# Two-slot staging of the odd half in the inverse-W stage, with the vector engine's output step moved one channel later

A Trainium2 kernel in raw Bass, reviewed for correctness before it was run.

## The reference

~~~python
import numpy as np
import jax
import jax.numpy as jnp
def _softmax(x, axis=-1):
    return jax.nn.softmax(x, axis=axis)
def _gelu(x):
    return jax.nn.gelu(x, approximate=True)
def _silu(x):
    return jax.nn.silu(x)
def _sigmoid(x):
    return jax.nn.sigmoid(x)
def _layernorm(x, axis=-1, eps=1e-5):
    m = jnp.mean(x, axis=axis, keepdims=True)
    v = jnp.var(x, axis=axis, keepdims=True)
    return (x - m) / jnp.sqrt(v + eps)
def _scatter_add(tgt, idx, src, axis=0):
    return tgt.at[idx].add(src)
def _segment_sum(src, seg, n):
    return jax.ops.segment_sum(src, seg, n)
kernel_name = 'mk_conv_seq_d1_conv_nhwc768_943412'
def setup_inputs(seed: int = 0):
    np.random.seed(seed)
    _w = jnp.asarray
    def _rec_inputs():
        import jax
        import jax.numpy as jnp
        _gk = jax.random.key(seed)
        x = -4.65e-05 + 0.9999 * jax.random.normal(jax.random.fold_in(_gk, 1), (2, 128, 256, 768), jnp.float32)
        return x
    x = _rec_inputs()
    def _L0_conv_setup():
        import jax, jax.numpy as jnp
        import numpy as np
        DIM = 768
        N_BLOCKS = 8
        BLOCK = DIM // N_BLOCKS
        HIDDEN = BLOCK * 1
        LAMBDA = 0.01
        def _softshrink(x, lam):
            return jnp.sign(x) * jnp.maximum(jnp.abs(x) - lam, 0.0)
        key = jax.random.key(seed)
        ks = jax.random.split(key, 5)
        B, H, W = (2, 128, 256)
        x = jax.random.normal(ks[0], (B, H, W, DIM), dtype=jnp.float32)
        std = 0.02
        w1r = std * jax.random.truncated_normal(ks[1], -2.0, 2.0, (N_BLOCKS, BLOCK, HIDDEN), jnp.float32)
        w1i = std * jax.random.truncated_normal(ks[2], -2.0, 2.0, (N_BLOCKS, BLOCK, HIDDEN), jnp.float32)
        w2r = std * jax.random.truncated_normal(ks[3], -2.0, 2.0, (N_BLOCKS, HIDDEN, BLOCK), jnp.float32)
        w2i = std * jax.random.truncated_normal(ks[4], -2.0, 2.0, (N_BLOCKS, HIDDEN, BLOCK), jnp.float32)
        b1r = jnp.zeros((N_BLOCKS, HIDDEN), jnp.float32)
        b1i = jnp.zeros((N_BLOCKS, HIDDEN), jnp.float32)
        b2r = jnp.zeros((N_BLOCKS, BLOCK), jnp.float32)
        b2i = jnp.zeros((N_BLOCKS, BLOCK), jnp.float32)
        return {'x': x, 'w1r': w1r, 'w1i': w1i, 'b1r': b1r, 'b1i': b1i, 'w2r': w2r, 'w2i': w2i, 'b2r': b2r, 'b2i': b2i}
    _L0_conv_all = _L0_conv_setup()
    _L0_conv_in = {k: v for k, v in _L0_conv_all.items() if k in ('w1r', 'w1i', 'b1r', 'b1i', 'w2r', 'w2i', 'b2r', 'b2i', )}
    del _L0_conv_all
    return {
        "x": x,
        "L0_conv_w1r": _L0_conv_in["w1r"],
        "L0_conv_w1i": _L0_conv_in["w1i"],
        "L0_conv_b1r": _L0_conv_in["b1r"],
        "L0_conv_b1i": _L0_conv_in["b1i"],
        "L0_conv_w2r": _L0_conv_in["w2r"],
        "L0_conv_w2i": _L0_conv_in["w2i"],
        "L0_conv_b2r": _L0_conv_in["b2r"],
        "L0_conv_b2i": _L0_conv_in["b2i"],
    }
def reference(x, L0_conv_w1r, L0_conv_w1i, L0_conv_b1r, L0_conv_b1i, L0_conv_w2r, L0_conv_w2i, L0_conv_b2r, L0_conv_b2i):
    import jax
    import jax.numpy as jnp
    def _L0_conv_ref(x, w1r, w1i, b1r, b1i, w2r, w2i, b2r, b2i):
        import jax, jax.numpy as jnp
        import numpy as np
        DIM = 768
        N_BLOCKS = 8
        BLOCK = DIM // N_BLOCKS
        HIDDEN = BLOCK * 1
        LAMBDA = 0.01
        def _softshrink(x, lam):
            return jnp.sign(x) * jnp.maximum(jnp.abs(x) - lam, 0.0)
        B, H, W, D = x.shape
        residual = x
        xf = jnp.fft.rfft2(x, axes=(1, 2), norm='ortho')
        xf = xf.reshape(B, H, W // 2 + 1, N_BLOCKS, BLOCK)
        xr, xi = (jnp.real(xf), jnp.imag(xf))
        o1r = jnp.einsum('bhwns,nse->bhwne', xr, w1r) - jnp.einsum('bhwns,nse->bhwne', xi, w1i) + b1r
        o1i = jnp.einsum('bhwns,nse->bhwne', xr, w1i) + jnp.einsum('bhwns,nse->bhwne', xi, w1r) + b1i
        o1r = jax.nn.relu(o1r)
        o1i = jax.nn.relu(o1i)
        o2r = jnp.einsum('bhwne,nes->bhwns', o1r, w2r) - jnp.einsum('bhwne,nes->bhwns', o1i, w2i) + b2r
        o2i = jnp.einsum('bhwne,nes->bhwns', o1r, w2i) + jnp.einsum('bhwne,nes->bhwns', o1i, w2r) + b2i
        o2r = _softshrink(o2r, LAMBDA)
        o2i = _softshrink(o2i, LAMBDA)
        xc = (o2r + 1j * o2i).reshape(B, H, W // 2 + 1, D)
        out = jnp.fft.irfft2(xc, s=(H, W), axes=(1, 2), norm='ortho')
        return out + residual
    def _gn(v, G=32, eps=1e-5):
        B_, H_, W_, C_ = v.shape
        g = v.reshape(B_, H_, W_, G, C_ // G)
        m = jnp.mean(g, axis=(1, 2, 4), keepdims=True)
        s = jnp.var(g, axis=(1, 2, 4), keepdims=True)
        return ((g - m) / jnp.sqrt(s + eps)).reshape(v.shape)
    def _ln_c(v, eps=1e-6):
        m = jnp.mean(v, axis=-1, keepdims=True)
        s = jnp.var(v, axis=-1, keepdims=True)
        return (v - m) / jnp.sqrt(s + eps)
    def _ln_t(v, eps=1e-5):
        m = jnp.mean(v, axis=-1, keepdims=True)
        s = jnp.var(v, axis=-1, keepdims=True)
        return (v - m) / jnp.sqrt(s + eps)
    def _to_tokens(v):
        B_, H_, W_, C_ = v.shape
        return v.reshape(B_, H_ * W_, C_)
    def _from_tokens(t, like):
        return t.reshape(like.shape)
    x = _L0_conv_ref(x, L0_conv_w1r, L0_conv_w1i, L0_conv_b1r, L0_conv_b1i, L0_conv_w2r, L0_conv_w2i, L0_conv_b2r, L0_conv_b2i)
    return x
_drawn_inputs = setup_inputs
def setup_inputs(seed=0):
    import zlib
    import numpy as np
    out = dict(_drawn_inputs(seed))
    spreads = {'L0_conv_b1r': (0.0, 0.522),
     'L0_conv_b1i': (0.0, 0.521),
     'L0_conv_b2r': (0.0, 0.1),
     'L0_conv_b2i': (0.0, 0.1)}
    factors = {}
    for name, (base, spread) in spreads.items():
        noise = np.random.default_rng([zlib.crc32(name.encode()), seed]).standard_normal(out[name].shape)
        drawn = base * np.exp(spread * noise) if base else spread * noise
        out[name] = jnp.asarray(drawn.astype(out[name].dtype))
    for name, factor in factors.items():
        out[name] = (out[name] * factor).astype(out[name].dtype)
    return out
~~~

## The kernel before

This version passed the check below.

~~~python
from contextlib import ExitStack
import concourse.bass as bass
import numpy as np
from concourse import mybir
from concourse.alu_op_type import AluOpType as ALU
F32 = mybir.dt.float32
ACT = mybir.ActivationFunctionType
B, H, W, D = 2, 128, 256, 768
NB = 8
C = D // NB
WH = W // 2
K = H // 2 + 1
KM = H - K
NP = WH // 2
T = 2 * NP + 1
UNITS = B * NB
LAMBDA = 0.01
GROUPS = 8
LAG = 4
BIAS = 2
SLOTS = 2
def dft_constants():
    h = np.arange(H)[:, None]
    w = np.arange(WH)[:, None]
    k = np.arange(K)[None, :]
    kw = np.concatenate([2 * np.arange(NP) + 1, 2 * np.arange(NP), [WH]])
    angle = 2 * np.pi * ((w * kw[None, :]) % W) / W
    a = np.stack([np.cos(angle), -np.sin(angle)], axis=2) / np.sqrt(W)
    a[:, -1, 1] = 0.0
    a = a.reshape(WH, 2 * T)
    angle = 2 * np.pi * ((h * k) % H) / H
    s, c = np.sin(angle) / np.sqrt(H), np.cos(angle) / np.sqrt(H)
    s[:, K - 1] = 0.0
    hf = np.concatenate([s, c, -s], axis=1)
    kh = np.concatenate([np.arange(K), -np.arange(1, KM + 1)])[:, None]
    angle = 2 * np.pi * ((kh * h.T) % H) / H
    hi = np.concatenate([np.cos(angle), np.sin(angle)], axis=1) / np.sqrt(H)
    wt = np.arange(WH)[None, :]
    def row(kw, im):
        angle = 2 * np.pi * ((kw * wt) % W) / W
        twice = 1.0 if kw in (0, WH) else 2.0
        return (-np.sin(angle) if im else np.cos(angle)) * twice / np.sqrt(W)
    odd = [row(2 * j + 1, im) for j in range(NP) for im in (0, 1)]
    even = [row(0, 0)] + [row(2 * j, im) for j in range(1, NP) for im in (1, 0)] + [row(WH, 0)]
    wi = np.concatenate([np.concatenate(odd), np.concatenate(even)], axis=1)
    every = np.concatenate([a, hf, hi, wi], axis=1)
    return np.ascontiguousarray(every, dtype=np.float32)
A0, HF0 = 0, 2 * T
HI0 = HF0 + 3 * K
WI0 = HI0 + 2 * H
NCONST = WI0 + 2 * WH
def build(nc, x, w1r, w1i, b1r, b1i, w2r, w2i, b2r, b2i, consts, out):
    xv = x.rearrange("b h (j w) (n c) -> b n w h j c", j=2, c=C)
    ov = out.rearrange("b h (j w) (n c) -> b n w h j c", j=2, c=C)
    with ExitStack() as ctx:
        def sb(name, shape):
            return ctx.enter_context(nc.sbuf_tensor(name, shape, F32))
        def sem(name):
            return ctx.enter_context(nc.semaphore(name))
        X = sb("X", [128, H, 2, C])
        YZ = sb("YZ", [128, 2 * T, C])
        const = sb("const", [128, NCONST])
        w1 = sb("w1", [C, 3, C])
        w2 = sb("w2", [C + 1, 3, C])
        b1 = sb("b1", [C, 2])
        work = sb("work", [128, 2312])
        def piece(at, *shape):
            n = int(np.prod(shape))
            v = work[:, at:at + n]
            names = "abc"[:len(shape)]
            return v.rearrange(f"p ({' '.join(names)}) -> p {' '.join(names)}", **dict(zip(names, shape)))
        Xs = piece(0, SLOTS, 2, H)
        o1 = piece(512, SLOTS, 2, H)
        Yr = piece(1024, SLOTS, 2, C)
        PiS = piece(1408, SLOTS, 2 * K)
        res = piece(1928, SLOTS, 2, C)
        A1 = piece(0, SLOTS, 2, H)
        A2 = piece(512, SLOTS, 2, H)
        fold = piece(1024, SLOTS, 2, H)
        G = piece(1536, SLOTS, 2 * H)
        Os = work[:, 2048:2048 + H]
        psum = [ctx.enter_context(nc.psum_tensor(f"ps{i}", [128, 512], F32)) for i in range(8)]
        P = psum[0:2]
        M1 = psum[2:4]
        M2 = psum[4:6]
        PA = psum[6:8]
        Acol = const[:, A0:A0 + 2 * T]
        SCS = const[:, HF0:HF0 + 3 * K]
        HIc = const[:, HI0:HI0 + H]
        HIs = const[:, HI0 + H:HI0 + 2 * H]
        WIo = const[:, WI0:WI0 + WH]
        WIe = const[:, WI0 + WH:WI0 + 2 * WH]
        def view(start, group, step, n):
            return bass.AP(tensor=YZ[:].tensor, offset=start * C,
                           ap=[[2 * T * C, 128], [group * C, 2], [step * C, n], [1, C]])
        Z_rows = view(0, 2 * NP + 1, 1, H)
        Z_im = view(1, 2 * NP - 1, 2, NP)
        Z_re = view(0, 2 * NP + 3, 2, NP)
        counted = {e: {n: sem(n) for n in names} for e, names in {
            "pe": ("h_done", "mix1_done", "mix2_done", "ih_done", "a_done", "iw_done"),
            "act": ("yr_ready", "pi_ready", "o1_ready", "g_ready", "y_ready", "odd_ready"),
            "dve": ("xs_ready", "clip_ready", "z_ready", "a12_ready", "out_ready"),
            "pool": ("fold_ready", "row_added", "last_added"),
        }.items()}
        (h_done, mix1_done, mix2_done, ih_done, a_done, iw_done) = counted["pe"].values()
        (yr_ready, pi_ready, o1_ready, g_ready, y_ready, odd_ready) = counted["act"].values()
        (xs_ready, clip_ready, z_ready, a12_ready, out_ready) = counted["dve"].values()
        (fold_ready, row_added, last_added) = counted["pool"].values()
        weights_ready = sem("weights_ready")
        pool_waits = sem("pool_waits")
        const_in = sem("const_in")
        weights_in = sem("weights_in")
        x_in = sem("x_in")
        res_in = [sem(f"res_in{i}") for i in range(SLOTS)]
        stored = [sem(f"stored{i}") for i in range(LAG)]
        WEIGHT_DMAS = 8
        def made(n):
            return n + 1 + BIAS
        def freed(n):
            return n - SLOTS + 1 + BIAS
        def x_loads(u):
            return 16 * (2 * GROUPS + H // 2 * (u - 1))
        block = ctx.enter_context(nc.Block())
        @block.sync
        def _(sp):
            def load_weights(n):
                for dst, src in ((w1[:, 0, :], w1r[n]), (w1[:, 1, :], w1i[n]),
                                 (w2[0:C, 1, :], w2r[n]), (w2[0:C, 2, :], w2i[n]),
                                 (b1[:, 0:1], b1r[n].rearrange("(c a) -> c a", a=1)),
                                 (b1[:, 1:2], b1i[n].rearrange("(c a) -> c a", a=1)),
                                 (w2[C:C + 1, 1, :], b2r[n].rearrange("(a c) -> a c", a=1)),
                                 (w2[C:C + 1, 2, :], b2i[n].rearrange("(a c) -> a c", a=1))):
                    sp.dma_start(dst, src).then_inc(weights_in, 16)
            def load_unit(b, n):
                for g in range(GROUPS):
                    rows = slice(g * H // GROUPS, (g + 1) * H // GROUPS)
                    sp.dma_start(X[:, rows], xv[b, n][:, rows]).then_inc(x_in, 16)
            def finish_unit(v, b, n, nxt):
                def turn(i, d, load=True, store=True, replace=True):
                    p = LAG * i + d
                    if load:
                        for r in range(SLOTS):
                            sp.wait_ge(row_added, freed(H * v + 2 * p + r))
                            sp.dma_start(res[:, r], xv[b, n][:, bass.ds(2 * p + r, 1)].rearrange(
                                "w h j c -> w (h j) c")).then_inc(res_in[r], 16)
                    if store:
                        sp.wait_ge(row_added, made(H * v + 2 * p - 1))
                        rows = bass.ds(2 * p - 2, 2)
                        sp.dma_start(ov[b, n][:, rows], X[:, rows]).then_inc(stored[(d - 1) % LAG], 16)
                    if replace:
                        sp.wait_ge(stored[d], 16 * (H // 2 // LAG * v + i))
                        rows = bass.ds(2 * p - 2 * LAG, 2)
                        sp.dma_start(X[:, rows], xv[nxt[0], nxt[1]][:, rows]).then_inc(x_in, 16)
                sp.wait_ge(out_ready, made(C * v + C - 1))
                for d in range(LAG):
                    turn(0, d, store=d > 0, replace=False)
                with sp.Fori(1, H // 2 // LAG) as i:
                    for d in range(LAG):
                        turn(i, d)
                for d in range(LAG):
                    turn(H // 2 // LAG, d, load=False, store=d == 0)
            def next_weights(u, n):
                sp.wait_ge(mix2_done, made(T * u + T - 1))
                load_weights(n)
            sp.dma_start(const[:], consts).then_inc(const_in, 16)
            load_unit(0, 0)
            load_weights(0)
            sp.wait_ge(fold_ready, made(C - 1))
            load_unit(1, 0)
            next_weights(0, 0)
            with sp.Fori(0, NB - 1) as k:
                finish_unit(2 * k, 0, k, (0, k + 1))
                next_weights(2 * k + 1, k + 1)
                finish_unit(2 * k + 1, 1, k, (1, k + 1))
                next_weights(2 * k + 2, k + 1)
            finish_unit(UNITS - 2, 0, NB - 1, (1, NB - 1))
            sp.wait_ge(last_added, made(C - 1))
            for g in range(GROUPS):
                rows = slice(g * H // GROUPS, (g + 1) * H // GROUPS)
                sp.dma_start(ov[1, NB - 1][:, rows], X[:, rows]).then_inc(stored[g % LAG], 16)
            for s in range(LAG):
                sp.wait_ge(stored[s], 16 * (H // 2 // LAG * (UNITS - 1) + GROUPS // LAG))
        @block.tensor
        def _(pe):
            def h_sums(u, t, slot):
                pe.wait_ge(yr_ready, made(T * u + t))
                pe.matmul(P[slot][0:C, 0:2 * K], Yr[:, slot, 0, :], SCS[:, K:3 * K], start=True, stop=True)
                pe.matmul(P[slot][0:C, 2 * K:4 * K], Yr[:, slot, 1, :], SCS[:, 0:2 * K],
                          start=True, stop=True).then_inc(h_done, 1)
            def mix1(u, t, slot):
                pe.wait_ge(xs_ready, made(T * u + t))
                m = M1[slot]
                pe.matmul(m[0:C, 0:H], w1[:, 0, :], Xs[0:C, slot, 0, :], start=True, stop=False)
                pe.matmul(m[0:C, 0:H], w1[:, 2, :], Xs[0:C, slot, 1, :], start=False, stop=True)
                pe.matmul(m[0:C, H:2 * H], w1[:, 1, :], Xs[0:C, slot, 0, :], start=True, stop=False)
                pe.matmul(m[0:C, H:2 * H], w1[:, 0, :], Xs[0:C, slot, 1, :],
                          start=False, stop=True).then_inc(mix1_done, 1)
            def mix2(u, t, slot):
                pe.wait_ge(o1_ready, made(T * u + t))
                m = M2[slot][:, 0:2 * C]
                pe.matmul(m, o1[0:C + 1, slot, 0, :], w2[:, 1:3, :], start=True, stop=False)
                pe.matmul(m, o1[0:C, slot, 1, :], w2[0:C, 0:2, :], start=False, stop=True).then_inc(mix2_done, 1)
            def phase1(u):
                if not (isinstance(u, int) and u == 0):
                    pe.wait_ge(out_ready, made(C * (u - 1) + C - 1))
                h_sums(u, 0, 0)
                h_sums(u, 1, 1)
                pe.wait_ge(weights_ready, u + 1)
                mix1(u, 0, 0)
                def pair(t):
                    for d in range(2):
                        pe.wait_ge(xs_ready, freed(T * u + t + d))
                        h_sums(u, t + d, d)
                        pe.wait_ge(o1_ready, freed(T * u + t + d - 1))
                        mix1(u, t + d - 1, 1 - d)
                        pe.wait_ge(z_ready, freed(T * u + t + d - 2))
                        mix2(u, t + d - 2, d)
                with pe.Fori(0, (NP - 1) // 3) as i:
                    for d in range(3):
                        pair(6 * i + 2 * d + 2)
                pe.wait_ge(xs_ready, freed(T * u + T - 1))
                h_sums(u, T - 1, 0)
                pe.wait_ge(o1_ready, freed(T * u + T - 2))
                mix1(u, T - 2, 1)
                pe.wait_ge(z_ready, freed(T * u + T - 3))
                mix2(u, T - 3, 0)
                pe.wait_ge(o1_ready, freed(T * u + T - 1))
                mix1(u, T - 1, 0)
                pe.wait_ge(z_ready, freed(T * u + T - 2))
                mix2(u, T - 2, 1)
                pe.wait_ge(z_ready, freed(T * u + T - 1))
                mix2(u, T - 1, 0)
            def ih(u, c, slot):
                pe.wait_ge(a12_ready, made(C * u + c))
                pe.wait_ge(g_ready, freed(C * u + c))
                for g in range(2):
                    p = P[slot][:, g * H:(g + 1) * H]
                    pe.matmul(p, A1[:, slot, g, :], HIc, start=True, stop=False)
                    last = pe.matmul(p, A2[:, slot, g, :], HIs, start=False, stop=True)
                last.then_inc(ih_done, 1)
            def a_forward(u, c, slot):
                pe.wait_ge(fold_ready, made(C * u + c))
                pe.wait_ge(y_ready, freed(C * u + c))
                pe.matmul(PA[slot][:, 0:H], fold[:, slot, 0, :], Acol[:, 0:H], start=True, stop=True)
                pe.matmul(PA[slot][:, H:2 * T], fold[:, slot, 1, :], Acol[:, H:2 * T],
                          start=True, stop=True).then_inc(a_done, 1)
            def iw(u, c, slot):
                pe.wait_ge(g_ready, made(C * u + c))
                pe.wait_ge(out_ready, freed(C * u + c))
                pe.matmul(M1[slot][:, 0:H], WIe, G[:, slot, H:2 * H], start=True, stop=True)
                pe.matmul(M1[slot][:, H:2 * H], WIo, G[:, slot, 0:H], start=True, stop=True).then_inc(iw_done, 1)
            def phase2(u, forward):
                def channel(c, slot, first=False):
                    ih(u, c, slot)
                    if forward:
                        a_forward(u + 1, c, slot)
                    if not first:
                        iw(u, c - 1, 1 - slot)
                channel(0, 0, first=True)
                channel(1, 1)
                for c in range(2, 6):
                    channel(c, c % 2)
                with pe.Fori(1, C // 6) as i:
                    for d in range(6):
                        channel(6 * i + d, d % 2)
                iw(u, C - 1, 1)
            for s in counted["pe"].values():
                pe.sem_inc(s, BIAS)
            pe.wait_ge(const_in, 16)
            with pe.Fori(0, C // 4) as i:
                for d in range(4):
                    a_forward(0, 4 * i + d, d % 2)
            phase1(0)
            phase2(0, True)
            with pe.Fori(1, UNITS - 1) as u:
                phase1(u)
                phase2(u, True)
            phase1(UNITS - 1)
            phase2(UNITS - 1, False)
        @block.scalar
        def _(act):
            Y = YZ[:].rearrange("p (k a) c -> p k a c", a=2)
            def copy_pi(u, t, slot):
                act.wait_ge(h_done, made(T * u + t))
                act.activation(PiS[0:C, slot], P[slot][0:C, 2 * K:4 * K], ACT.Copy).then_inc(pi_ready, 1)
            def relu(u, t, slot):
                act.wait_ge(mix1_done, made(T * u + t))
                act.activation(o1[0:C, slot, 0, :], M1[slot][0:C, 0:H], ACT.Relu, bias=b1[:, 0:1])
                act.activation(o1[0:C, slot, 1, :], M1[slot][0:C, H:2 * H], ACT.Relu,
                               bias=b1[:, 1:2]).then_inc(o1_ready, 1)
            def copy_yr(u, t, slot, k):
                act.activation(Yr[:, slot], Y[:, bass.ds(k, 1)].rearrange("p k a c -> p (k a) c"),
                               ACT.Copy).then_inc(yr_ready, 1)
            def phase1(u):
                act.wait_ge(y_ready, made(C * u + C - 1))
                copy_yr(u, 0, 0, 0)
                copy_yr(u, 1, 1, NP)
                copy_pi(u, 0, 0)
                def step(t, d, k):
                    if k is not None:
                        act.wait_ge(h_done, freed(T * u + t + 1))
                        copy_yr(u, t + 1, 1 - d, k)
                    act.wait_ge(xs_ready, freed(T * u + t))
                    copy_pi(u, t, d)
                    act.wait_ge(mix2_done, freed(T * u + t - 1))
                    relu(u, t - 1, 1 - d)
                step(1, 1, 1)
                with act.Fori(0, (NP - 2) // 2) as j:
                    for i in (2 * j + 1, 2 * j + 2):
                        step(2 * i, 0, NP + i)
                        step(2 * i + 1, 1, i + 1)
                step(T - 3, 0, 2 * NP - 1)
                step(T - 2, 1, 2 * NP)
                step(T - 1, 0, None)
                act.wait_ge(mix2_done, freed(T * u + T - 1))
                relu(u, T - 1, 0)
            def copy_y(u, c, slot):
                act.wait_ge(a_done, made(C * u + c))
                act.activation(YZ[:, :, bass.ds(c, 1)], PA[slot][:, 0:2 * T].rearrange("p (n a) -> p n a", a=1),
                               ACT.Copy).then_inc(y_ready, 1)
            def copy_g(u, c, slot):
                act.wait_ge(ih_done, made(C * u + c))
                act.wait_ge(iw_done, freed(C * u + c))
                act.activation(G[:, slot], P[slot][:, 0:2 * H], ACT.Copy).then_inc(g_ready, 1)
            def copy_odd(u, c, slot):
                act.wait_ge(iw_done, made(C * u + c))
                act.wait_ge(out_ready, made(C * u + c - 1))
                act.activation(Os, M1[slot][:, H:2 * H], ACT.Copy).then_inc(odd_ready, 1)
            def phase2(u, forward):
                act.wait_ge(row_added, H * u + BIAS)
                def channel(c, slot, first=False):
                    copy_g(u, c, slot)
                    if forward:
                        act.wait_ge(a12_ready, made(C * u + c))
                        copy_y(u + 1, c, slot)
                    if not first:
                        copy_odd(u, c - 1, 1 - slot)
                channel(0, 0, first=True)
                channel(1, 1)
                for c in range(2, 6):
                    channel(c, c % 2)
                with act.Fori(1, C // 6) as i:
                    for d in range(6):
                        channel(6 * i + d, d % 2)
                copy_odd(u, C - 1, 1)
            for s in counted["act"].values():
                act.sem_inc(s, BIAS)
            copy_y(0, 0, 0)
            copy_y(0, 1, 1)
            with act.Fori(1, C // 2) as i:
                copy_y(0, 2 * i, 0)
                copy_y(0, 2 * i + 1, 1)
            phase1(0)
            phase2(0, True)
            with act.Fori(1, UNITS - 1) as u:
                phase1(u)
                phase2(u, True)
            phase1(UNITS - 1)
            phase2(UNITS - 1, False)
        @block.vector
        def _(dve):
            def combine(u, t, slot):
                dve.wait_ge(pi_ready, made(T * u + t))
                pr, pi, xs = P[slot][0:C, 0:2 * K], PiS[0:C, slot], Xs[0:C, slot]
                dve.tensor_tensor(xs[:, :, 0:K], pr.rearrange("p (a k) -> p a k", a=2),
                                  pi.rearrange("p (a k) -> p a k", a=2), ALU.add)
                dve.tensor_tensor(xs[:, 0, K:H], pr[:, 1:1 + KM], pi[:, 1:1 + KM], ALU.subtract)
                dve.tensor_tensor(xs[:, 1, K:H], pi[:, K + 1:K + 1 + KM], pr[:, K + 1:K + 1 + KM],
                                  ALU.subtract).then_inc(xs_ready, 1)
            def clip(u, t, slot, m, z):
                dve.wait_ge(mix2_done, made(T * u + t))
                dve.tensor_scalar(z, m, LAMBDA, -LAMBDA, ALU.min, ALU.max).then_inc(clip_ready, 1)
            def shrink(u, t, slot, m, z):
                dve.wait_ge(clip_ready, made(T * u + t))
                dve.tensor_tensor(z, m, z, ALU.subtract).then_inc(z_ready, 1)
            def prepare(u):
                dve.wait_ge(weights_in, 16 * WEIGHT_DMAS * (u + 1))
                dve.tensor_scalar(w1[:, 2, :], w1[:, 1, :], -1.0, None, ALU.mult)
                dve.tensor_scalar(w2[0:C, 0, :], w2[0:C, 2, :], -1.0, None, ALU.mult)
                dve.memset(o1[C:C + 1, 0, 0, :], 1.0)
                dve.memset(o1[C:C + 1, 1, 0, :], 1.0).then_inc(weights_ready, 1)
            pairs = YZ[:].rearrange("p (k a) c -> p k a c", a=2)
            z_nyq = pairs[:, 2 * NP]
            mix2_out = [m[:, 0:2 * C].rearrange("p (a c) -> p a c", a=2) for m in M2]
            mix2_out_of = (mix2_out[0], mix2_out[1][:, ::-1])
            def z_of(j, d):
                return pairs[:, bass.ds(d * NP + j, 1)].rearrange("p k a c -> p (k a) c")
            def phase1(u):
                prepare(u)
                combine(u, 0, 0)
                combine(u, 1, 1)
                def step(t, i, d):
                    z = z_of(i - 1, d)
                    dve.wait_ge(mix1_done, freed(T * u + t))
                    combine(u, t, d)
                    clip(u, t - 2, d, mix2_out_of[d], z)
                    shrink(u, t - 2, d, mix2_out_of[d], z)
                with dve.Fori(0, (NP - 1) // 3) as j:
                    for d in range(3):
                        step(6 * j + 2 * d + 2, 3 * j + d + 1, 0)
                        step(6 * j + 2 * d + 3, 3 * j + d + 1, 1)
                step(T - 1, NP, 0)
                z = z_of(NP - 1, 1)
                clip(u, T - 2, 1, mix2_out_of[1], z)
                shrink(u, T - 2, 1, mix2_out_of[1], z)
                m = mix2_out[0]
                clip(u, T - 1, 0, m, z_nyq)
                dve.wait_ge(clip_ready, made(T * u + T - 1))
                dve.tensor_tensor(z_nyq[:, 0], m[:, 0], z_nyq[:, 0], ALU.subtract)
                dve.tensor_tensor(z_nyq[:, 1], z_nyq[:, 1], m[:, 1], ALU.subtract).then_inc(z_ready, 1)
            def gather(u, c, slot):
                def at(v, n):
                    return v[:, :, :, bass.ds(c, 1)].rearrange("p g n a -> p g (n a)")
                dve.tensor_copy(A1[:, slot], at(Z_rows, H))
                a2 = A2[:, slot].rearrange("p g (n a) -> p g n a", a=2)
                dve.tensor_scalar(a2[:, :, :, 0], at(Z_im, NP), -1.0, None, ALU.mult)
                dve.tensor_copy(a2[:, :, :, 1], at(Z_re, NP)).then_inc(a12_ready, 1)
            def write_out(u, c, slot, forward):
                if forward:
                    dve.wait_ge(fold_ready, made(C * (u + 1) + c))
                    place = [X[:, :, j, bass.ds(c, 1)].rearrange("p h a -> p (h a)") for j in (0, 1)]
                else:
                    dve.wait_ge(last_added, freed(c))
                    place = [fold[:, slot, j, :] for j in (0, 1)]
                dve.wait_ge(odd_ready, made(C * u + c))
                even = M1[slot][:, 0:H]
                dve.tensor_tensor(place[0], even, Os, ALU.add)
                dve.tensor_tensor(place[1], even, Os, ALU.subtract).then_inc(out_ready, 1)
            def phase2(u, forward):
                dve.wait_ge(z_ready, made(T * u + T - 1))
                gather(u, 0, 0)
                gather(u, 1, 1)
                def channel(c, slot):
                    dve.wait_ge(ih_done, freed(C * u + c))
                    gather(u, c, slot)
                    write_out(u, c - 2, slot, forward)
                for c in range(2, 6):
                    channel(c, c % 2)
                with dve.Fori(1, C // 6) as i:
                    for d in range(6):
                        channel(6 * i + d, d % 2)
                for c in (C - 2, C - 1):
                    write_out(u, c, c % 2, forward)
            def fold_first(c, slot):
                dve.wait_ge(a_done, freed(c))
                lo, hi = (X[:, :, j, bass.ds(c, 1)].rearrange("p h a -> p (h a)") for j in (0, 1))
                dve.tensor_tensor(fold[:, slot, 0, :], lo, hi, ALU.subtract)
                dve.tensor_tensor(fold[:, slot, 1, :], lo, hi, ALU.add).then_inc(fold_ready, 1)
            for s in counted["dve"].values():
                dve.sem_inc(s, BIAS)
            dve.wait_ge(x_in, 16 * GROUPS)
            with dve.Fori(0, C // 4) as i:
                for d in range(4):
                    fold_first(4 * i + d, d % 2)
            phase1(0)
            phase2(0, True)
            with dve.Fori(1, UNITS - 1) as u:
                phase1(u)
                phase2(u, True)
            phase1(UNITS - 1)
            phase2(UNITS - 1, False)
        @block.gpsimd
        def _(pool):
            def alone():
                pool.sem_inc(pool_waits, 1)
            def add_rows(v, i):
                for d in range(2):
                    pool.wait_ge(res_in[d], 16 * (NP * v + i + 1))
                    row = X[:, bass.ds(2 * i + d, 1)].rearrange("p h j c -> p (h j) c")
                    pool.tensor_tensor(row, row, res[:, d], ALU.add).then_inc(row_added, 1)
            def add_unit(v):
                with pool.Fori(0, NP // 2) as i:
                    add_rows(v, 2 * i)
                    add_rows(v, 2 * i + 1)
            def fold_channel(u, c, slot):
                pool.wait_ge(a_done, freed(C * u + c))
                lo, hi = (X[:, :, j, bass.ds(c, 1)].rearrange("p h a -> p (h a)") for j in (0, 1))
                pool.tensor_tensor(fold[:, slot, 0, :], lo, hi, ALU.subtract)
                pool.tensor_tensor(fold[:, slot, 1, :], lo, hi, ALU.add).then_inc(fold_ready, 1)
            def fold_unit(u):
                pool.wait_ge(xs_ready, made(T * (u - 1) + T - 1))
                alone()
                pool.wait_ge(x_in, x_loads(u))
                alone()
                with pool.Fori(0, C // 4) as i:
                    for d in range(4):
                        fold_channel(u, 4 * i + d, d % 2)
            def add_last(c, slot):
                pool.wait_ge(out_ready, made(C * (UNITS - 1) + c))
                for j in range(2):
                    xc = X[:, :, j, bass.ds(c, 1)].rearrange("p h a -> p (h a)")
                    last = pool.tensor_tensor(xc, xc, fold[:, slot, j, :], ALU.add)
                last.then_inc(last_added, 1)
            for s in counted["pool"].values():
                pool.sem_inc(s, BIAS)
            fold_unit(1)
            with pool.Fori(1, UNITS - 1) as u:
                add_unit(u - 1)
                fold_unit(u + 1)
            add_unit(UNITS - 2)
            pool.wait_ge(x_in, x_loads(UNITS))
            with pool.Fori(0, C // 4) as i:
                for d in range(4):
                    add_last(4 * i + d, d % 2)
def kernel(x, L0_conv_w1r, L0_conv_w1i, L0_conv_b1r, L0_conv_b1i,
           L0_conv_w2r, L0_conv_w2i, L0_conv_b2r, L0_conv_b2i):
    import concourse.bacc as bacc
    from concourse.bass_utils import run_bass_kernel_spmd
    nc = bacc.Bacc("TRN2", target_bir_lowering=False, num_devices=1)
    arrays = {
        "x": x, "w1r": L0_conv_w1r, "w1i": L0_conv_w1i, "b1r": L0_conv_b1r, "b1i": L0_conv_b1i,
        "w2r": L0_conv_w2r, "w2i": L0_conv_w2i, "b2r": L0_conv_b2r, "b2i": L0_conv_b2i,
        "consts": dft_constants(),
    }
    arrays = {f"in_{k}": np.ascontiguousarray(v) for k, v in arrays.items()}
    args = [nc.dram_tensor(k, v.shape, F32, kind="ExternalInput").ap() for k, v in arrays.items()]
    out = nc.dram_tensor("out", (B, H, W, D), F32, kind="ExternalOutput").ap()
    build(nc, *args, out)
    r = run_bass_kernel_spmd(nc, [arrays], core_ids=[0])
    return r.results[0]["out"]
~~~

## The change

In phase 2 the scalar engine copies the odd half of each channel's inverse W transform from PSUM to `Os`, and the vector engine then combines it with the even half into the two output columns. The change gives `Os` two slots, so the copy for one channel can run while the vector engine still reads the previous one. It also moves `write_out` from two to three channels behind `gather`, so that the vector engine reaches it when the odd half is already staged. The wait on `out_ready` in `copy_odd` is relaxed to match the two slots.

~~~diff
--- before.py
+++ after.py
@@ -77,9 +77,9 @@
         A1 = piece(0, SLOTS, 2, H)
         A2 = piece(512, SLOTS, 2, H)
         fold = piece(1024, SLOTS, 2, H)
         G = piece(1536, SLOTS, 2 * H)
-        Os = work[:, 2048:2048 + H]
+        Os = piece(2048, SLOTS, H)
         psum = [ctx.enter_context(nc.psum_tensor(f"ps{i}", [128, 512], F32)) for i in range(8)]
         P = psum[0:2]
         M1 = psum[2:4]
         M2 = psum[4:6]
@@ -323,10 +323,10 @@
                 act.wait_ge(iw_done, freed(C * u + c))
                 act.activation(G[:, slot], P[slot][:, 0:2 * H], ACT.Copy).then_inc(g_ready, 1)
             def copy_odd(u, c, slot):
                 act.wait_ge(iw_done, made(C * u + c))
-                act.wait_ge(out_ready, made(C * u + c - 1))
-                act.activation(Os, M1[slot][:, H:2 * H], ACT.Copy).then_inc(odd_ready, 1)
+                act.wait_ge(out_ready, freed(C * u + c))
+                act.activation(Os[:, slot], M1[slot][:, H:2 * H], ACT.Copy).then_inc(odd_ready, 1)
             def phase2(u, forward):
                 act.wait_ge(row_added, H * u + BIAS)
                 def channel(c, slot, first=False):
                     copy_g(u, c, slot)
@@ -423,24 +423,25 @@
                     dve.wait_ge(last_added, freed(c))
                     place = [fold[:, slot, j, :] for j in (0, 1)]
                 dve.wait_ge(odd_ready, made(C * u + c))
                 even = M1[slot][:, 0:H]
-                dve.tensor_tensor(place[0], even, Os, ALU.add)
-                dve.tensor_tensor(place[1], even, Os, ALU.subtract).then_inc(out_ready, 1)
+                dve.tensor_tensor(place[0], even, Os[:, slot], ALU.add)
+                dve.tensor_tensor(place[1], even, Os[:, slot], ALU.subtract).then_inc(out_ready, 1)
             def phase2(u, forward):
                 dve.wait_ge(z_ready, made(T * u + T - 1))
                 gather(u, 0, 0)
                 gather(u, 1, 1)
                 def channel(c, slot):
                     dve.wait_ge(ih_done, freed(C * u + c))
                     gather(u, c, slot)
-                    write_out(u, c - 2, slot, forward)
+                    if not (isinstance(c, int) and c < 3):
+                        write_out(u, c - 3, 1 - slot, forward)
                 for c in range(2, 6):
                     channel(c, c % 2)
                 with dve.Fori(1, C // 6) as i:
                     for d in range(6):
                         channel(6 * i + d, d % 2)
-                for c in (C - 2, C - 1):
+                for c in (C - 3, C - 2, C - 1):
                     write_out(u, c, c % 2, forward)
             def fold_first(c, slot):
                 dve.wait_ge(a_done, freed(c))
                 lo, hi = (X[:, :, j, bass.ds(c, 1)].rearrange("p h a -> p (h a)") for j in (0, 1))
~~~

## The check

The check is the build for the chip, then a run in the instruction-level simulator with its race detector on. The run must end, and the outputs must be finite and agree with the reference within bounds. The ways it can end:

A. it passes
B. a data race: two accesses to the same memory (SBUF, PSUM or DRAM) that nothing orders, a PSUM bank conflict among them
C. a semaphore race: a wait that different increments can meet, or an increment or clear that is not ordered with a wait and can change what the wait sees
D. deadlock or hang: instructions wait on each other for ever, whether the build finds the cycle, the simulator stops, or the run times out
E. NaN or inf turns up in an output or on the way
F. wrong values: finite, but they differ from the reference by more than the check allows
G. a read of memory that was never written or still holds another tile's data, or an access out of bounds
H. the build refuses the kernel: no space, an operand or instruction that the hardware rules do not allow, or a check of the builder such as low-precision accumulation
I. the chip stops the program with an error

## The review, before the run

**Space for `Os`.** `piece(2048, SLOTS, H)` covers columns 2048 to 2304 of `work`, which has 2312. `G` ends at 1536 + 512 = 2048, so the two do not meet. The only other user of these columns is `res` (1928 to 2312), which now overlaps both slots.
- `res` after `Os`: `finish_unit` begins with `sp.wait_ge(out_ready, made(C * v + C - 1))`, which follows every read of both slots.
- `Os` after `res`: ACT's phase 2 begins with `act.wait_ge(row_added, H * u + BIAS)`, which follows every Pool row addition of the earlier units.

Both orders cover slot 1 as well as slot 0.

**Reuse of an `Os` slot.** ACT writes `Os[:, slot]` for channel c after `out_ready >= freed(C*u+c)`, which is C*u+c+1. With the bias of 2, that means `write_out(c-2)` has finished, and it was the last reader of the slot. At c = 0 this reaches back to channel 94 of the previous unit, and at c = 1 to channel 95. The slot parities agree because C is even. DVE reads the slot after `odd_ready >= made(C*u+c)`. Safe.

**PSUM banks.** ACT's copy for c+1 may now run beside DVE's `write_out(c)`. They read `M1[1-slot]` and `M1[slot]`, which are different banks. The Trainium skill's PSUM page counts even two reads of one bank and quadrant as a collision, so same-bank pairs matter.
- `copy_odd(c)` against `write_out(c)`: ordered by `odd_ready`.
- `iw(c+2)` against both: ordered by `pe.wait_ge(out_ready, freed(...))`.
- `copy_odd(c+2)`: follows `iw(c+2)`.

**Counts and slots of `write_out`.** Channel 2 is skipped, and channels 3, 4 and 5 write 0, 1 and 2. The loop runs i = 1 to 15 with d = 0 to 5 and writes 3 to 92. The tail writes 93, 94 and 95. That is 3 + 90 + 3 = 96 increments, in order and each once. The slot passed is `1 - slot`, and (c-3) mod 2 equals 1 - (c mod 2). The tail uses `c % 2`. In the loop c is an expression, so the `isinstance` guard lets it through; its smallest channel is 6 - 3 = 3. Safe.

**Deadlock, the place that deserves the least trust.** PE's channel c runs `iw(c-1)`, which needs out(c-3). DVE now makes out(c-3) in its own channel c, behind `gather(c)`.
- `gather(c)` needs ih(c-2), from PE's channel c-2.
- out(c-3) needs odd(c-3), from ACT's channel c-2. That needs iw(c-3), in PE's channel c-2, and out(c-5), in DVE's channel c-2.
- out(c-3) also needs Pool's fold(c-3), which needs `a_done` of c-5.
- PE's ih(c) comes before `iw(c-1)` and needs only gather(c) and g(c-2).

Every edge goes to an earlier channel or to an earlier step of the same one. At the start, `write_out(0)` needs odd(0), and iw(0) and iw(1) need only the previous unit's outputs. At the end, iw(95) needs out(93), the first of the tail, which needs odd(93) from ACT's channel 94. No cycle.

**Unit boundary.** ACT may enter the next phase 1 while DVE still does channels 94 and 95. `copy_yr` writes columns 1024 to 1408, which those do not touch. `copy_pi` waits for `h_done`, and PE enters phase 1 only after `out_ready` is complete. DVE's memset of the `o1` row over `A2` follows `write_out(95)`, hence odd(95), iw(95), g(95) and ih(95).

**Last unit.** `write_out` stages into `fold[slot]` after `last_added >= freed(c)`, and `add_last(c)` waits for `out_ready`. The later issue only gives Pool more time.

**X columns.** `write_out(c)` still waits for `fold_ready` of the same c, so Pool's read comes first.

**Shapes and numerics.** `Os[:, slot]` is [128, 128] fp32 and is written in full before it is read. Each `tensor_tensor` has one PSUM input and one SBUF input. The arithmetic is unchanged.

Chances: A 94%, B 2%, C 0.5%, D 1.5%, E 0.2%, F 0.8%, G 0.3%, H 0.6%, I 0.1%.
Forecast: A.

## The result

The version passed the check.

## Which parts matter

Each of these was run through the same check:

- the change without its part at lines 81 to 81 (from `Os = work[:, 2048:2048 + H]`) of the kernel before: was refused by the build ("AssertionError: activation free size mismatch: AP[0] has 1 elements per partition, AP[1] has 128 elements per partition /   line 354, in _: phase2(0, True) /   line 339, in phase2: channel(1, 1)")
- the change without its part at lines 327 to 328 (from `act.wait_ge(out_ready, made(C * u + c - 1))`) of the kernel before: was refused by the build ("AssertionError: activation free size mismatch: AP[0] has 256 elements per partition, AP[1] has 128 elements per partition /   line 354, in _: phase2(0, True) /   line 339, in phase2: channel(1, 1)")
- the change without its part at lines 427 to 428 (from `dve.tensor_tensor(place[0], even, Os, ALU.add)`) of the kernel before: was refused by the build ("AssertionError: tensor_tensor free size mismatch: AP[0] has 128 elements per partition, AP[2] has 256 elements per partition /   line 457, in _: phase2(0, True) /   line 439, in phase2: channel(c, c % 2)")

## Why

The version passed. The left-out runs show only that three parts belong together. Without the new `Os = piece(2048, SLOTS, H)`, the build stops in `copy_odd` with 1 element against 128. Without the `copy_odd` part it stops with 256 against 128. Without the part in `write_out`'s arithmetic it stops with 128 against 256. All three are shape refusals, so no run above isolates the relaxed wait or the move to three channels. The rest is read from the code.

**Reuse of an `Os` slot.** `copy_odd(c)` waits `act.wait_ge(out_ready, freed(C * u + c))`. That value is C·u + c + 1, of which 2 is bias, so C·u + c − 1 outputs are done, the last being channel c−2, the previous reader of the slot. The order also arrives by another road. `iw(c)` has the same wait on `out_ready`, and ACT waits for `iw_done` of c. By these lines ACT's own wait is implied; dropping it was not run.

**PSUM banks.** ACT's copy for c+1 may now overlap DVE's `write_out(c)`. The eight `[128, 512]` fp32 tensors are 2 KiB per partition, one bank each, and the two use `M1[1 - slot]` and `M1[slot]`. Same-bank pairs stay ordered by `iw_done`, by `odd_ready`, and by PE's wait on `out_ready` before `iw`. In `channel`, the call `write_out(u, c - 3, 1 - slot, forward)` must flip the slot. With plain `slot`, DVE would read the other bank, which `iw(c-2)` may still be writing, since `odd_ready` of c−3 says nothing about it (not run).

**Counts.** Channels 3 to 5 write outputs 0 to 2. Fifteen trips of six write 3 to 92. The tail writes 93 to 95. That is 96 per unit. Had the tail stayed at `(C - 2, C - 1)`, only 95 increments would come. `iw(95)` and `copy_odd(95)` would still pass, but PE's next `phase1` waits for `made(C * (u - 1) + C - 1)`, which is 96 outputs, and would hang (not run).

**Deadlock margin.** On PE, `iw(c-1)` stands in channel c, before `ih(c+1)` in channel c+1. On DVE, each `gather` stands before the `write_out` of the same channel. PE at `iw(c-1)` waits for output c−3. With a lag of 3, DVE makes it in channel c, behind `gather(c)`, which needs only ih(c−2), already issued. With a lag of 6 it would stand behind `gather(c+3)`, which needs ih(c+1), and PE holds that behind `iw(c-1)`: a cycle. A lag of 5 needs ih(c), which PE issues before `iw(c-1)`. So three leaves room (lags above three were not run).

**Shared columns.** `Os` spans 2048 to 2304 and lies inside `res`, 1928 to 2312. The sync engine loads `res` only after `sp.wait_ge(out_ready, made(C * v + C - 1))`. ACT enters phase 2 only after `act.wait_ge(row_added, H * u + BIAS)`, and Pool's 32 trips of four rows give 128 = H per unit. Both waits cover the new second slot without change.

**What stays open.** Whether two slots with the old lag of two would pass, whether the old wait would pass beside the new slots, and whether anything became faster: none of these was run.

## On a chip

The pass does not show the newly possible overlap of an ACT read and a DVE read of two PSUM banks on silicon. The Trainium skill's PSUM page reports accesses to different banks as clean in its measurements, and the code keeps the pair on different `M1` tensors. Any gain in time is shown by nothing above.

## The review in hindsight

The forecast was right. Two steps decided it: the count "3 + 90 + 3 = 96 increments, in order and each once", which closes the hang at the unit boundary, and the walk through PE's `iw(c-1)`, DVE's `gather(c)` and the output of c−3, which closes the deadlock. The overlay with `res` was checked in both directions and for both slots.

Three things were thin. The deadlock paragraph names g(c−2) without tracing ACT's own queue. There `copy_g(c-2)` stands behind `copy_odd(c-4)`, which needs output c−6 from DVE's channel c−3. The edge does go to an earlier channel, so the conclusion stands. The review also proved a lag of three safe without saying how far it is from the edge; by the lines the cycle first closes at six. It rested the slot reuse on ACT's wait alone and did not note that PE's wait before `iw` already gives the same order.

## What to carry to other kernels

When a buffer gains a slot and a consumer moves later, change the buffer and every index together and recheck every wait, then recount increments over prologue, loop and tail against the waits at the unit's end. Here leaving out any of three coupled parts was refused by the build on shapes, but a refusal of that kind says nothing about the waits. For the lag, follow each engine's program order to see which later step the delayed increment now stands behind. Where a wait is relaxed, list the pairs that may newly overlap and check that they use different PSUM banks, since the Trainium skill's PSUM page counts even two reads of one bank and quadrant as a collision.
